# A change to a kernel

A Trainium2 kernel in raw Bass. Each change is traced through the code before it is run; then its result is given, and at the end why.

## The inputs

From the reference program:

~~~python
kernel_name = 'mk_gnn_ffn_d2_gnn_r8_1fa3ff'
~~~

The reference program's inputs, by name, type and shape:

~~~text
x: float32 [3750, 512]
src: int32 [60000]
dst: int32 [60000]
edge_type_8: int32 [60000]
edge_weight: float32 [60000]
L0_gnn_Wfc: float32 [8, 64, 512]
L0_gnn_Wa: float32 [8, 128]
L0_gnn_w1: float32 [256, 512]
L0_gnn_b1: float32 [256]
L0_gnn_w2: float32 [512, 256]
L0_gnn_b2: float32 [512]
L0_gnn_ln_g: float32 [512]
L0_gnn_ln_b: float32 [512]
L0_ffn_gate_weight: float32 [512, 16]
L0_ffn_w1: float32 [16, 512, 512]
L0_ffn_b1: float32 [16, 512]
L0_ffn_w2: float32 [16, 512, 512]
L0_ffn_b2: float32 [16, 512]
L1_gnn_W: float32 [512, 512]
L1_gnn_a_src: float32 [8, 64]
L1_gnn_a_dst: float32 [8, 64]
L1_gnn_et_emb: float32 [8, 8]
L1_gnn_ln_gamma: float32 [512]
L1_gnn_ln_beta: float32 [512]
L1_ffn_Wr: float32 [8, 512]
L1_ffn_br: float32 [8]
L1_ffn_W1: float32 [8, 512, 256]
L1_ffn_b1: float32 [8, 256]
L1_ffn_W2: float32 [8, 256, 512]
L1_ffn_b2: float32 [8, 512]
~~~

## The kernel

This version passes the check below. Parts that the changes do not touch are left out, as marked.

~~~python
from contextlib import ExitStack
import concourse.bass as bass
from concourse import mybir
F32 = mybir.dt.float32
BF16 = mybir.dt.bfloat16
I32 = mybir.dt.int32
ALU = mybir.AluOpType
ACT = mybir.ActivationFunctionType
AX = mybir.AxisListType.X
P = 128
N = 3750
D = 512
KC = D // P
NT = -(-N // P)
NPAD = NT * P
H, DH = 8, 64
E = 60000
CH = 16
GE = 256
J = GE // P
GC = 15
CL = GC * GE
EPAD = CH * CL
NG = EPAD // GE
NGR = -(-E // GE)
GS = 3
NB_PE = GC - GS
PHASES = 2
WIDE_PICK = 2 * GE
PB = NB_PE * GE // (PHASES * WIDE_PICK)
SR = PB * WIDE_PICK
PICKS = PHASES * CH * PB
SBT = 6
LEAD = 4
# ... lines 35 to 42 stand in the diff
PICKS_BEFORE = (1, 0)
STEPS_AT = (18, 21, 25, 27, 29, 33)
PEN_PARTS = 4
# ... lines 46 to 52 stand in the diff
OPEN = 4
SCALE_BLOCK = 16
SCALE_RING = 64
SLOTS = 8
LOOK = NT - SLOTS
RING = LOOK + 5
WIDE = RING + 7
WIDE_FROM = 128
WIDE_GROUP = 104
HD = D // 2
GP = NG // 2
WORD = 256
PAD_DST = NPAD - 1
EPS = 1e-5
BIG = 1.0e30
TB = 3
NB = NT // TB
BT = TB * P
DFF0 = 256
E0 = 16
CAP = N // E0 * 2
Q0 = 4
PQ = CAP // Q0
E1, DFF1 = 8, 256
F1 = DFF1 // P
MT = (2 * N + E1 * (P - 1)) // P
NEVER = 9999.0
assert PB * PHASES * WIDE_PICK + GS * GE == CL and all(len(a) == GC + GS for a in TURNS_AT) and PB * PHASES <= 6 and HT * H <= P and HT * 2 == NT
assert NT % TB == 0 and MT % TB == 0 and NGR < WORD and GP <= P and J == 2 and PQ * Q0 == CAP and NG >= NGR and P * CH * GC * J == EPAD
class Chain:
    def __init__(self, eng, sem):
        self.eng, self.sem, self.base, self.k, self.i, self.per = eng, sem, 0, 0, None, 0
    def enter(self, i, per):
        self.base, self.k, self.i, self.per = self.base + self.k, 0, i, per
    def leave(self, rounds):
        assert self.k == self.per, (self.k, self.per)
        self.base, self.k, self.i = self.base + rounds * self.per, 0, None
    def __call__(self, ins):
        self.k += 1
        ins.then_inc(self.sem, 1)
        if self.i is None:
            self.eng.wait_ge(self.sem, self.base + self.k)
        else:
            self.eng.wait_ge(self.sem, self.i * self.per + (self.base + self.k))
def wait_here(eng, sem, value, passed):
    eng.wait_ge(sem, value)
    eng.sem_inc(passed, 1)
def bcast_last(ap, n):
    return ap.unsqueeze(len(ap.shape)).to_broadcast([*ap.shape, n])
class Core:
    pass
def setup(k):
    nc = k.nc
    with ExitStack() as ctx:
        sem = lambda n: nc.alloc_semaphore(name="setup_" + n)
        sb = lambda n, s, d: ctx.enter_context(nc.sbuf_tensor("setup_" + n, s, d))
        consts_ready, chain_sem, pool_chain = sem("consts_ready"), sem("chain"), sem("pool_chain")
        gate_i = sb("gate_i", [P, 1], I32)
        pmod_i = sb("pmod_i", [P, 2], I32)
        pmod = sb("pmod", [P, 2], F32)
        q7 = sb("q7", [P, P], F32)
        spread_at = sb("spread_at", [P, HT * H + P], F32)
        shifts = sb("shifts", [P, 30], I32)
        one_i = sb("one_i", [P, 30], I32)
        with nc.Block() as block:
            @block.gpsimd
            def _(pool):
                chain = Chain(pool, pool_chain)
                g = nc.gpsimd
                iota = lambda out, pattern, base=0, up=0: g.iota(out, pattern=pattern, base=base, channel_multiplier=up, allow_small_or_imprecise_dtypes=True)
                g.iota(gate_i[:, :], pattern=[[0, 1]], base=0, channel_multiplier=1)
                iota(k.steps[:, :], [[1, STEPS]])
                iota(k.node[:, :], [[P, NT]], up=1)
                iota(q7[:, :], [[0, CH], [1, H]])
                iota(spread_at[:, :], [[1, HT * H + P]], base=-HT * H)
                g.memset(one_i[:, :], 1)
                chain(g.iota(shifts[:, :], pattern=[[-1, 30]], base=29, channel_multiplier=0))
                pool.sem_inc(consts_ready, 1)
                g.memset(k.ones[:, :], 1.0)
                chain(g.memset(k.ident_wide[:, :], 0.0))
# ... lines 133 to 163 left out
def front(k, name, layer, I, w_dram, w_rows, a_heads):
    nc = k.nc
    slope = 0.01 if layer == 0 else 0.2
    with ExitStack() as ctx:
# ... lines 168 to 250 left out
        z_ready, z_copied, z_stored = sem("z_ready"), sem("z_copied"), [sem(f"z_stored{u}") for u in range(ZS)]
# ... lines 252 to 274 left out
        z_bank = lambda n: k.ps[(6, 7, 4)[n % 3] if n < Z0 else (6, 7, 4, 5)[(n - Z0) % ZS]]
        z_slot = lambda n: 2 + n % 2 if n < Z0 else (n - Z0) % ZS
# ... lines 277 to 282 left out
        def project(pe, n, c):
            if c == 0:
                pe.wait_ge(hn_t_ready, n + 1)
                if n < Z0 and n >= 3:
                    pe.wait_ge(z_copied, n - 2)
                if n >= Z0 + ZS:
                    pe.wait_ge(z_copied, n - ZS + 1)
# ... lines 290 to 292 left out
        def take_z(act, n):
# ... lines 294 to 296 left out
            nc.scalar.copy(z_slots[z_slot(n)], z_bank(n)).then_inc(z_copied, 1)
        def store_z(eng, n):
            eng.wait_ge(z_copied, n + 1)
            eng.dma_start(k.z_rows.rearrange("(t p) d -> t p d", p=P)[n], z_slots[z_slot(n)]).then_inc(z_stored[z_slot(n)], 16)
        with nc.Block() as block:
# ... lines 302 to 403 left out
            def _(dve):
# ... lines 405 to 551 left out
                for u in range(2, ZS):
                    dve.wait_ge(z_stored[u], 16 * z_times(u, Z0))
# ... lines 554 to 575 left out
            def _(pe):
# ... lines 577 to 618 left out
                for n in range(NT):
# ... lines 620 to 627 left out
                    if n in Z_AT:
                        if n == Z_AT[0]:
# ... lines 630 to 632 left out
                        for c in range(KC):
                            project(pe, Z_AT.index(n), c)
# ... lines 635 to 677 left out
                for m in range(PICKS + 1):
                    if m < PICKS:
# ... lines 680 to 682 left out
                        if m == 0:
                            pe.wait_ge(z_copied, Z0)
# ... lines 685 to 708 left out
            def _(act):
# ... lines 710 to 726 left out
                for n in range(NT):
# ... lines 728 to 737 left out
                    if n - LEAD in Z_AT:
                        i = Z_AT.index(n - LEAD)
# ... lines 740 to 772 left out
        TG = 4
        TGS = -(-TURNS // TG)
        TR = 4
        turns_of = lambda u: range(u * TG, min(TURNS, (u + 1) * TG))
        backwards_of, values_of = (False, False, True, False, True), (0, 0, 1, 2, 1)
        ag = av.rearrange("p c g j h -> p (g j) c h")
        units = [(n, c) for n in range(Z0, NT) for c in range(KC)]
        units_to = (0,) + UNITS_TO[layer] + (len(units),)
        projected = lambda n: Z0 + units_to[n + 1] // KC
# ... lines 782 to 784 left out
        class Softmax:
# ... lines 786 to 795 left out
            def sync(sp):
# ... lines 797 to 799 left out
                for b in range(Z0 // TB):
                    reload(b * TB, TB)
                for n in range(Z0, NT - 1):
# ... lines 803 to 846 left out
                    v.tensor_scalar(cc[:, 2, 0, :], k.chunk_sel[:, 1:CH + 1], out[:, CL - 1:CL], None, ALU.mult).then_inc(to_pe, 1)
                    turns[0] += 1
                    dve.wait_ge(from_pe, turns[0])
                    chain(v.tensor_copy(rows[:, :], k.ps[0][0:H, CH:2 * CH]))
                    v.tensor_tensor_scan(carry_sum[:, 1:CH + 1], rows[:, :], k.ps[0][0:H, 0:CH], 0.0, ALU.mult, ALU.add).then_inc(to_pe, 1)
                    turns[0] += 1
                    dve.wait_ge(from_pe, turns[0])
                    chain(v.tensor_tensor(back[:, :], k.ps[1][:, 0:CH], k.chunk_sel[:, 1:CH + 1], ALU.mult))
                    chain(v.tensor_reduce(init[:, :], back[:, :], AX, ALU.add))
                    chain(v.scalar_tensor_tensor(out[:, :], flags[:, 1, :], init[:, 0:1], out[:, :], ALU.mult, ALU.add))
                if layer == 0:
                    dve.wait_ge(bounds_ready, 4 * PEN_PARTS)
                else:
                    dve.wait_ge(bounds_loaded, 16)
                v.tensor_copy(pen[:, 0:1], bounds[:, TO_FIRST, CL - 1:CL])
                v.memset(carry[:, :], -BIG)
                v.memset(carry_sum[:, :], 0.0)
                chain(v.tensor_copy(pen[:, 1:2], bounds[:, TO_LAST, 0:1]))
                for n in range(2):
                    v.tensor_scalar(cc[:, n, 1, :], k.chunk_sel[:, 1:CH + 1], pen[:, n:n + 1], None, ALU.mult)
                s_dst = spread_out
                far = scan(s_dst, d, False)
                chain(v.scalar_tensor_tensor(s_dst[:, :], far, init[:, 0:1], s_dst[:, :], ALU.add, ALU.max))
                chain(v.tensor_tensor(e[:, :], e[:, :], s_dst[:, :], ALU.add))
                chain(v.scalar_tensor_tensor(e[:, :], e[:, :], slope, e[:, :], ALU.mult, ALU.max))
                if layer == 1:
                    chain(v.tensor_tensor(e[:, :], e[:, :], wide[:, 0:CL], ALU.mult))
                    dve.sem_inc(wide_read, 1)
                upto = spread_out
                far = scan(upto, e, False)
                chain(v.scalar_tensor_tensor(upto[:, :], far, init[:, 0:1], upto[:, :], ALU.add, ALU.max))
                far = scan(d, upto, True)
                chain(v.scalar_tensor_tensor(d[:, :], far, init[:, 0:1], d[:, :], ALU.add, ALU.max))
                if layer == 1:
                    chain(v.tensor_scalar(d[:, :], d[:, :], 0.0, None, ALU.max))
                for n in range(PIECES):
                    at = slice(n * PW, (n + 1) * PW)
                    v.tensor_tensor(e[:, at], e[:, at], d[:, at], ALU.subtract).then_inc(to_act, 1)
                dve.wait_ge(flags_ready, 1)
                chain(v.tensor_copy(pen[:, 2:3], flags[:, 1, CL - 1:CL]))
                v.tensor_scalar(cc[:, 2, 1, :], k.chunk_sel[:, 1:CH + 1], pen[:, 2:3], None, ALU.mult)
                dve.wait_ge(from_act, PIECES)
                scan_sum(d, spread_out)
                total = spread_out
                far = scan(total, d, True)
                for n in range(PIECES):
                    at = slice(n * PW, (n + 1) * PW)
                    v.scalar_tensor_tensor(total[:, at], far[:, at], init[:, 0:1], total[:, at], ALU.add, ALU.max).then_inc(logs_in, 1)
                for n in range(PIECES):
                    at = slice(n * PW, (n + 1) * PW)
                    dve.wait_ge(logs_out, n + 1)
                    v.tensor_tensor(e[:, at], e[:, at], total[:, at], ALU.subtract).then_inc(to_act, 1)
                dve.wait_ge(to_act, 2 * PIECES)
                for u in range(0, TGS, 2):
                    dve.wait_ge(back_pe, turns_of(u)[-1] + 1)
                    take_back(v.tensor_copy, u).then_inc(back_out, 1)
            @staticmethod
            def scalar(act):
                def take_upto(n):
                    for t in range(done[0], n):
                        take_z(act, t)
                    done[0] = n
                done = [Z0]
                if layer == 0:
                    act.wait_ge(bounds_ready, 4 * PEN_PARTS)
                else:
                    act.wait_ge(bounds_loaded, 16)
                    take_upto(projected(0))
                    act.wait_ge(wide_read, 1)
                for a, kind in enumerate((PREV, TO_FIRST)):
                    ins = nc.scalar.activation(flags[:, a, :], bounds[:, kind, :], ACT.Relu, bias=k.ones[:, 0:1])
                ins.then_inc(flags_ready, 1)
                take_upto(projected(2))
                for n in range(PIECES):
                    at = slice(n * PW, (n + 1) * PW)
                    act.wait_ge(to_act, n + 1)
                    nc.scalar.activation(spread_out[:, at], e[:, at], ACT.Exp).then_inc(from_act, 1)
                take_upto(projected(4))
                for n in range(PIECES):
                    at = slice(n * PW, (n + 1) * PW)
# ... lines 927 to 932 stand in the diff
                    nc.scalar.activation(e[:, at], e[:, at], ACT.Exp).then_inc(from_act, 1)
                take_upto(NT)
                for u in range(1, TGS, 2):
                    act.wait_ge(back_pe, turns_of(u)[-1] + 1)
                    take_back(nc.scalar.copy, u).then_inc(back_act, 1)
            @staticmethod
            def tensor(pe):
                for n in range(5):
                    for t, c in units[units_to[n]:units_to[n + 1]]:
                        project(pe, t, c)
                    pe.wait_ge(to_pe, 2 * n + 1)
                    nc.tensor.matmul(k.ps[0][0:H, 0:2 * CH], k.head_sel[:, :], cc[:, values_of[n], :, :].rearrange("p a c -> p (a c)"),
                                     start=True, stop=True).then_inc(from_pe, 1)
                    pe.wait_ge(to_pe, 2 * n + 2)
                    shifted = carry[:, 2:CH + 2] if backwards_of[n] else (carry_sum if values_of[n] == 2 else carry)[:, 0:CH]
# ... lines 948 to 956 stand in the diff
                        pe.wait_ge((back_out, back_act)[u % 2], (u - TR) // 2 + 1)
                    nc.tensor.transpose(k.ps[2 + u % TR][:, n % TG * P:(n % TG + 1) * P], e[:, n * P:(n + 1) * P], k.ident[:, :]).then_inc(back_pe, 1)
        return Softmax
def aggregate(k, name, layer, softmax):
    nc = k.nc
    with ExitStack() as ctx:
        sem = lambda n: nc.alloc_semaphore(name=name + n)
        sb = lambda n, s, d: ctx.enter_context(nc.sbuf_tensor(name + n, s, d))
        zg = k.zg
        onehot = sb("onehot", [P, RING, J, P], F32)
        lanes_copied, scales_ready, onehot_ready, msg_ready, summed, zeroed, evicted, slot_free = (
            sem(n) for n in ("lanes_copied", "scales_ready", "onehot_ready", "msg_ready", "summed", "zeroed", "evicted", "slot_free"))
        cleared, shift_ready, act_chain, std_ready, inverse_ready = (sem(n) for n in ("cleared", "shift_ready", "act_chain", "std_ready", "inverse_ready"))
        if layer == 1:
            shift, total = (k.weights[:, :, n] for n in range(2))
            squares = k.token_slots[:, 0:NT, 1].bitcast(F32)
        gathered = [[sem(f"gathered{r}_{j}") for j in range(J)] for r in range(SLOTS)]
        lanes = k.banks[:, OPEN + 1, 0:P]
        scales = k.banks[:, 6:8, :].rearrange("p b n -> p (b n)")
        slot = lambda g: (g + 1) % SLOTS
        def onehot_slot(n):
            return n % RING if n < WIDE_FROM else RING + n - WIDE_FROM if n < WIDE_FROM + WIDE - RING else onehot_slot(n - WIDE)
        def onehot_before(n):
            return n - RING if n < WIDE_FROM else -1 if n < WIDE_FROM + WIDE - RING else n - WIDE
        def onehot_at(n):
            at = onehot_slot(n)
            return onehot[:, at, :, :] if at < RING else k.alpha[:, (at - RING) * J * P:(at - RING + 1) * J * P].rearrange("p (j n) -> p j n", j=J)
        def look(g):
            return min(LOOK + g // SCALE_BLOCK, RING - 1 if g < WIDE_GROUP else NT)
        extra_blocks = -(-(WIDE - RING) * J * P // (SCALE_BLOCK * J * H))
        assert (extra_blocks - 1) * SCALE_BLOCK <= WIDE_FROM - RING
        with nc.Block() as block:
            @block.scalar
            def _(act):
                softmax.scalar(act)
                softmax.done(act)
                softmax.reloaded(act)
                chain = Chain(act, act_chain)
                bank = lambda t: k.banks[:, (t + 1) % OPEN, :]
                def begin(t):
                    if layer == 0:
                        nc.scalar.copy(bank(t), k.zero_bf[:, 0:1].to_broadcast([P, D])).then_inc(zeroed, 1)
                    else:
                        nc.scalar.activation(bank(t), k.x[:, t, :], ACT.Identity, bias=shift[:, t:t + 1], scale=k.rstd[:, t:t + 1]).then_inc(zeroed, 1)
                def moments(t):
                    chain(nc.scalar.activation(k.res_shift[:, t:t + 1], total[:, t:t + 1], ACT.Copy, scale=-1.0 / D))
                    chain(nc.scalar.activation(bank(t), k.acc_all[:, t, :], ACT.Square, bias=k.res_shift[:, t:t + 1], accum_out=squares[:, t:t + 1]))
                if layer == 0:
                    act.sem_inc(zeroed, OPEN)
                else:
                    act.wait_ge(shift_ready, 1)
                    act.wait_ge(cleared, 1)
                    for t in range(OPEN):
                        begin(t)
                for t in range(NT):
                    if t < NT - 1:
                        act.wait_ge(summed, act.value_load(k.tile_end[0:1, t:t + 1], min_val=1, max_val=STEPS))
                    else:
                        act.wait_ge(summed, STEPS)
                    sums = dict(accum_out=total[:, t:t + 1]) if layer == 1 else {}
                    nc.scalar.activation(k.acc_all[:, t, :], bank(t), ACT.Copy, **sums).then_inc(evicted, 1)
                    act.wait_ge(evicted, t + 1)
                    if layer == 1:
                        moments(t)
                    if t + OPEN < NT:
                        begin(t + OPEN)
                if layer == 1:
                    nc.scalar.activation(squares, squares, ACT.Sqrt, bias=k.eps[:, 0:1], scale=1.0 / D).then_inc(std_ready, 1)
            @block.gpsimd
            def _(pool):
                softmax.gpsimd(pool)
                for g in range(NGR):
                    r = slot(g)
                    if g >= SLOTS:
                        pool.wait_ge(slot_free, g - SLOTS + 1)
                    for j in range(J):
                        n = g * J + j
                        pool.indirect_dma_start(zg[:, r, j, :], None, k.z_rows[:, :],
                                                bass.IndirectOffsetOnAxis(k.src_groups[:, n:n + 1], 0)).then_inc(gathered[r][j], 16)
            @block.sync
# ... lines 1037 to 2145 left out
        k.before = sb("before", [P, P], F32)
# ... lines 2147 to 2183 left out
        for layer in range(2):
# ... lines 2185 to 2241 left out
~~~

## The check

Each version is built for the chip and then run in the instruction-level simulator with its race detector on. The run must end, and the outputs must be finite and agree with the reference within bounds. A version can fail by a data race, a semaphore race, a deadlock, NaN or inf, wrong values, a read of memory that it has not written, or a refusal by the build. The simulator fills memory that was never written with NaN and refuses most reads of bytes that still belong to an earlier tile.

## Change 1, to the kernel above

~~~diff
--- before.py
+++ after.py
@@ -35,8 +35,8 @@
 HNS = 4
 DR = 5
 ZS = 4
-Z0 = 6
-Z_AT = (9, 12, 15, 18, 21, 24)
+Z0 = 9
+Z_AT = (8, 10, 12, 14, 16, 18, 20, 22, 24)
 ROW_SLOTS = 3
 TURNS_AT = ({**{50 + 3 * n: ("d", n) for n in range(GC - 3)}, 86: ("d", 12), 92: ("d", 13), 94: ("d", 14), 30: ("g", 0), 70: ("g", 1), 89: ("g", 2)},
             {**{30 + 3 * n: ("d", n) for n in range(GC - 3)}, 70: ("d", 12), 73: ("d", 13), 91: ("d", 14), 47: ("g", 0), 67: ("g", 1), 88: ("g", 2)})
@@ -46,7 +46,8 @@
 BOUNDS_AT = tuple(range(35, 35 + 3 * 4 * PEN_PARTS, 3))
 SPREADS_AT = tuple(range(2, 18, 2))
 MODS_AT = tuple(m + 2 for m in SPREADS_AT)
-UNITS_TO = ((10, 33, 47, 69, 83), (9, 37, 51, 76, 90))
+UNITS_TO = ((10, 33, 47, 69, 83), (9, 37, 51, 76, 84))
+LAST_Z = (NT, NT)
 OH = 4
 HT = NT // 2
 STEPS = NGR + NT - 1
@@ -927,6 +928,7 @@
                     act.wait_ge(logs_in, n + 1)
                     shift = dict(bias=k.tiny[:, 0:1]) if layer == 1 else {}
                     nc.scalar.activation(spread_out[:, at], spread_out[:, at], ACT.Ln, **shift).then_inc(logs_out, 1)
+                take_upto(LAST_Z[layer])
                 for n in range(PIECES):
                     at = slice(n * PW, (n + 1) * PW)
                     act.wait_ge(to_act, PIECES + n + 1)
@@ -948,9 +950,10 @@
                     nc.tensor.matmul(k.ps[1][:, 0:CH], k.head_sel_t[:, :], shifted, start=True, stop=True).then_inc(from_pe, 1)
                 for t, c in units[units_to[5]:]:
                     project(pe, t, c)
-                pe.wait_ge(z_copied, NT)
                 for n in range(TURNS):
                     u = n // TG
+                    if n == 2 * TG:
+                        pe.wait_ge(z_copied, NT)
                     if n % PT == 0:
                         pe.wait_ge(from_act, PIECES + n // PT + 1)
                     if n % TG == 0 and u >= TR:
~~~

### Trace

1. The hunks in order.
   - Constants: `Z0` goes 6 to 9. `Z_AT` becomes nine front positions, 8 to 24 in steps of 2. Touched are `z_bank`, `z_slot`, the `z_copied` and `z_stored` values, `units`, and the bounds of the reload loops.
   - `UNITS_TO[1]` ends in 84 instead of 90, and `LAST_Z = (NT, NT)` is new.
   - ScalarE: `take_upto(LAST_Z[layer])` is added between the Ln loop and the second Exp loop.
   - TensorE: `pe.wait_ge(z_copied, NT)` moves from before the transposes to `n == 2 * TG`, turn 8.

2. Shapes. NT = 30 and KC = 4, so `units` holds (30-9)*4 = 84 entries. `units_to` is (0,10,33,47,69,83,84) for layer 0 and (0,9,37,51,76,84,84) for layer 1. Both are monotone and inside the list. The last group is one unit in layer 0 and empty in layer 1. `Z0 // TB` is exactly 3, so the reload blocks cover tiles 0 to 8.

3. Front positions. TensorE projects tile i at iteration `Z_AT[i]`, and ScalarE takes it where `n - LEAD in Z_AT`, at iterations 12,14,...,28. The last is below 30, so all nine are taken. Does closer spacing block? Tile 3 at iteration 14 waits for `z_copied` 1, given at ScalarE iteration 12. Tile 8 at 24 waits for 6, whose tile 5 (projected at 18) is copied at 22. Each copy needs a projection already issued earlier, so these printed edges make no cycle. Other front waits are left out.

4. Banks at the seam. Tiles 0 to 8 cycle through 6,7,4, and waiting for `z_copied` n-2 covers tile n-3 in the same bank. Tiles 9,10,11,12 take 6,7,4,5 with no `z_copied` wait in `project`. Could tile 9 overwrite tile 6 in bank 6? `pe.wait_ge(z_copied, Z0)` at `m == 0` demands all nine copies first. From tile 13, value n-3 covers tile n-4, the previous user.

5. Slots. Tiles 0 to 8 alternate slots 2 and 3, five and four uses. Tiles 9 onward use 0,1,2,3. VectorE waits for `16 * z_times(u, Z0)`, which follows the constant. The waits in `take_z` and the body of `z_times` are left out.

6. Layer 0 rounds. ScalarE first takes to `projected(2)` = 9+47//4 = 20. Tile 19 ends at unit 44, before round 2. Before round 3, TensorE reaches unit 68, tile 26, needing `z_copied` 23. It stalls until the first Exp loop ends; those Exps need only VectorE work after round 2. Then ScalarE takes to 9+83//4 = 29. Tile 28 ends at unit 80, issued before round 4. Tile 29 needs 26, which that run supplies.

7. Layer 1 rounds. `projected(0)` = 11: tiles 9 and 10 need eight of the nine units. TensorE then stops at tile 15, needing 12, until `wide_read`. VectorE gives that after scan 0, which uses only round 0, already served. `projected(2)` = 21 needs 48 of 51 units. Tile 25, needing 22, waits behind the Exps, which need round 2 only. `projected(4)` = 30 needs all 84 units, issued before TensorE's wait for round 4. Logs come after round 4, so nothing circles back.

8. New take. In layer 0 it copies tile 29. Its final unit (index 83) follows round 4 with no wait on the second Exp loop. In layer 1 `done[0]` is already 30, so it is empty. The later `take_upto(NT)` is empty in both.

9. Moved wait. Turns 0 to 3 write bank 2 and turns 4 to 7 write bank 3. Projections occupy 6,7,4,5, so neither meets a pending copy. Turn 8 starts bank 4 just after the moved wait, bank 5 follows at turn 12, and bank 2 returns at turn 16 behind `back_out`. Does turn 0 still see finished `e`? `from_act` at PIECES+1 holds it. The wait at turn 8 needs copies that ScalarE issued before its second Exps, so no loop forms.

10. Early `take_back`. VectorE may now evacuate bank 2 before TensorE passes the `z_copied` wait. Its `back_pe` value comes from transposes issued after every projection; the Trainium skill's TensorE page says matmuls complete in program order, so projection reads of SBUF are over. Those transposes also waited for an Exp behind the final z copy on ScalarE's strict FIFO.

11. Weighing. No printed line yields a cycle, a bank clash or a bad count. The riskiest access is the bank 4 transpose at turn 8, closed by `pe.wait_ge(z_copied, NT)` before it. Residual risk lies in left-out front, store and reload lines under nine early tiles. The forecast is a pass.

Verdict before the run: it passes the check (chance of passing: 77 in 100).

### Result

The version passed the check. It also gave the right result on a Trainium2 chip.

## Why change 1 passed

A near version deadlocked:

~~~text
DeadlockException: Deadlock detected!
simulate(): machine quiescent with 45 timeline(s) still parked — deadlock:
  core 0 I-28897: parked on SemWait { wait: SyncWait { sync_type: semaphore, id: 139, ant_name: Some("front1_z_ready"), wait_mode: sem_ge_imm, wait_value: Some(31), wait_reg: None }, receive_overhead_ns: 4 }
  core 0 I-29495: parked on SemWait { wait: SyncWait { sync_type: semaphore, id: 206, ant_name: Some("aggregate1_slot_free"), wait_mode: sem_ge_imm, wait_value: Some(1), wait_reg: None }, receive_overhead_ns: 8 }
[cut]
~~~

From that version to this one:

~~~diff
--- before.py
+++ after.py
@@ -47,5 +47,6 @@
 SPREADS_AT = tuple(range(2, 18, 2))
 MODS_AT = tuple(m + 2 for m in SPREADS_AT)
-UNITS_TO = ((10, 33, 47, 69, 83), (9, 37, 51, 76, 90))
+UNITS_TO = ((10, 33, 47, 69, 83), (9, 37, 51, 76, 84))
+LAST_Z = (NT, NT)
 OH = 4
 HT = NT // 2
@@ -928,4 +929,5 @@
                     shift = dict(bias=k.tiny[:, 0:1]) if layer == 1 else {}
                     nc.scalar.activation(spread_out[:, at], spread_out[:, at], ACT.Ln, **shift).then_inc(logs_out, 1)
+                take_upto(LAST_Z[layer])
                 for n in range(PIECES):
                     at = slice(n * PW, (n + 1) * PW)
@@ -949,7 +951,8 @@
                 for t, c in units[units_to[5]:]:
                     project(pe, t, c)
-                pe.wait_ge(z_copied, NT)
                 for n in range(TURNS):
                     u = n // TG
+                    if n == 2 * TG:
+                        pe.wait_ge(z_copied, NT)
                     if n % PT == 0:
                         pe.wait_ge(from_act, PIECES + n // PT + 1)
~~~

The easiest break was the entry of `UNITS_TO[1]` that feeds `projected(4)`. With `Z0 = 9`, `units` holds (30 − 9) × 4 = 84 entries. The near version kept 90, so `projected = lambda n: Z0 + units_to[n + 1] // KC` gave 9 + 22 = 31. `take_upto(projected(4))` then asked ScalarE for tile index 30, although only tiles 0 to 29 exist. TensorE's slices simply clip at 84 entries, so no further projection could come. The message shows this: `front1_z_ready` parked at 31. That semaphore wait stands in a left-out line of `take_z`, but its value fits tile 30. The `aggregate1_slot_free` wait at 1 is likely downstream, because ScalarE never leaves `softmax.scalar`.

Here 84 gives 9 + 21 = 30, exactly NT. Layer 0 was safe in both versions: 9 + 83 // 4 = 29. In the kernel before the change, `Z0 = 6` protected the 90: 6 + 22 = 28. The deciding rule comes from the code: the last tile count asked for may not exceed NT. The early `take_upto(LAST_Z[layer])` and the moved `z_copied` wait do not cure the near version's hang.

The trace in hindsight. The forecast was right. Steps 2 and 7 decided it: 84 units, `units_to` ending (84, 84) in layer 1, and `projected(4)` = 30, so every tile that ScalarE takes exists. Step 6 names tile 26 and value 23; the stall there begins earlier, at tile 24, which needs 21 while 20 copies are done, and its argument that the first Exp loop releases it still stands. The passing check settles in the simulator the doubts of steps 3, 5 and 11 about left-out front, `take_z`, `z_times`, store and reload lines. The chip run separately gave the right result.

To carry over. When a change moves tiles out of a unit list by raising its start index, recompute every hand-written prefix count against the new list length, and check the tile index it gives the consumer, since a Python slice hides the excess on the producer's side.
